# A change to a kernel

A Trainium2 kernel in raw Bass for eight cores. Each change is traced through the code before it is run; then its result is given, and at the end why.

## The inputs

From the reference program:

~~~python
kernel_name = 'mk_recurrent_d1_jaxref_4096_8bd208'
def setup_inputs(seed: int = 0):
    np.random.seed(seed)
    _w = jnp.asarray
    def _L0_attn_setup():
        import jax, jax.numpy as jnp
        import numpy as np
        D_MODEL = 4096
        NUM_HEADS = 32
        HEAD_DIM = D_MODEL // NUM_HEADS
        Q_LAT = 12
        KV_LAT = 4
        B, S = (2, 2048)
        key = jax.random.key(seed)
        ks = jax.random.split(key, 6)
        sc = lambda fan_in: 1.0 / np.sqrt(fan_in)
        return {'x': jax.random.normal(ks[0], (B, S, D_MODEL), jnp.float32), 'Wq_d': jax.random.normal(ks[1], (D_MODEL, Q_LAT), jnp.float32) * sc(D_MODEL), 'bq_d': jnp.zeros((Q_LAT,), jnp.float32), 'W_qk': jax.random.normal(ks[2], (Q_LAT, NUM_HEADS * KV_LAT), jnp.float32) * sc(Q_LAT), 'b_qk': jnp.zeros((NUM_HEADS * KV_LAT,), jnp.float32), 'Wkv_d': jax.random.normal(ks[3], (D_MODEL, KV_LAT), jnp.float32) * sc(D_MODEL), 'bkv_d': jnp.zeros((KV_LAT,), jnp.float32), 'Wv_u': jax.random.normal(ks[4], (KV_LAT, NUM_HEADS * HEAD_DIM), jnp.float32) * sc(KV_LAT), 'bv_u': jnp.zeros((NUM_HEADS * HEAD_DIM,), jnp.float32), 'Wo': jax.random.normal(ks[5], (NUM_HEADS * HEAD_DIM, D_MODEL), jnp.float32) * sc(NUM_HEADS * HEAD_DIM), 'bo': jnp.zeros((D_MODEL,), jnp.float32)}
    _L0_attn_in = _L0_attn_setup()
    def _L0_ffn_setup():
        import jax, jax.numpy as jnp
        import numpy as np
        N_EXPERTS = 28
        TOP_K = 2
        RANK = 8
        LORA_ALPHA = 16
        SCALING = LORA_ALPHA / RANK
        TEMP = 1.0
        key = jax.random.key(seed)
        ks = jax.random.split(key, 5)
        B, S, D_IN, D_OUT = (4, 2048, 4096, 4096)
        x = jax.random.normal(ks[0], (B, S, D_IN), dtype=jnp.float32)
        base_W = jax.random.normal(ks[1], (D_OUT, D_IN), dtype=jnp.float32) * (1.0 / np.sqrt(D_IN))
        gate_W = jax.random.normal(ks[2], (N_EXPERTS, D_IN), dtype=jnp.float32) * (1.0 / np.sqrt(D_IN))
        lora_A = jax.random.normal(ks[3], (N_EXPERTS, RANK, D_IN), dtype=jnp.float32) * (1.0 / np.sqrt(D_IN))
        lora_B = jax.random.normal(ks[4], (N_EXPERTS, D_OUT, RANK), dtype=jnp.float32) * 0.01
        return {'x': x, 'base_W': base_W, 'gate_W': gate_W, 'lora_A': lora_A, 'lora_B': lora_B}
    _L0_ffn_in = _L0_ffn_setup()
    _d = {
        "L0_attn_x": _L0_attn_in["x"],
        "L0_attn_Wq_d": _L0_attn_in["Wq_d"],
        "L0_attn_bq_d": _L0_attn_in["bq_d"],
        "L0_attn_W_qk": _L0_attn_in["W_qk"],
        "L0_attn_b_qk": _L0_attn_in["b_qk"],
        "L0_attn_Wkv_d": _L0_attn_in["Wkv_d"],
        "L0_attn_bkv_d": _L0_attn_in["bkv_d"],
        "L0_attn_Wv_u": _L0_attn_in["Wv_u"],
        "L0_attn_bv_u": _L0_attn_in["bv_u"],
        "L0_attn_Wo": _L0_attn_in["Wo"],
        "L0_attn_bo": _L0_attn_in["bo"],
        "L0_ffn_base_W": _L0_ffn_in["base_W"],
        "L0_ffn_gate_W": _L0_ffn_in["gate_W"],
        "L0_ffn_lora_A": _L0_ffn_in["lora_A"],
        "L0_ffn_lora_B": _L0_ffn_in["lora_B"],
    }
    _x0 = _d["L0_attn_x"]
    _d["L0_attn_x"] = jax.random.normal(jax.random.fold_in(jax.random.key(seed), 1), (4, 2048, 4096), dtype=_x0.dtype)
    del _x0
    return _d
~~~

## The kernel

This version passes the check below.

~~~python
import math
from contextlib import ExitStack
import numpy as np
import concourse.bass as bass
import concourse.mybir as mybir
from concourse.bass_utils import run_bass_kernel_spmd
F32 = mybir.dt.float32
BF16 = mybir.dt.bfloat16
F16 = mybir.dt.float16
AF = mybir.ActivationFunctionType
ALU = mybir.AluOpType
AX = mybir.AxisListType
FULL_CFG = dict(D=4096, T=1024, H=32, DH=128, QL=12, KL=4, E=28, R=8)
def build(cfg):
    D, T, H, DH = cfg["D"], cfg["T"], cfg["H"], cfg["DH"]
    QL, KL, E, R = cfg["QL"], cfg["KL"], cfg["E"], cfg["R"]
    KT = D // 128
    NT = T // 128
    ER = E * R
    N1 = 128
    N2 = ER - N1
    CH = 512
    EPS = 1e-5
    NLA = ER + E
    NKI = KT + 2
    XR, SQR = 12, 4
    PR = 5
    F1S = 26
    STEPS = 256
    UA, UT = 4, 52
    def step(u):
        return u // 128, (u // 64) % 2, (u // 16) % 4, u % 16
    ffn_at = [[] for _ in range(STEPS)]
    for g in range(STEPS // 16):
        for i, (s0, n) in enumerate(((0, 5), (5, 5), (10, 6))):
            lo = 0
            for k in range(n):
                hi = -(-NKI * (k + 1) // n)
                ffn_at[16 * g + s0 + k].append((UA + 3 * g + i, lo, hi))
                lo = hi
    unit_end = {blk[-1][0]: u for u, blk in enumerate(ffn_at)}
    extra_at = [[] for _ in range(STEPS)]
    ends = sorted(unit_end.values())
    extra_at[6].append(("k", 0, 0))
    m_step = ends[2:2 + KT]
    for m in range(KT):
        extra_at[m_step[m]].append(("m", m, 0))
    for ph in range(3):
        extra_at[64 * (ph + 1) + 3].append(("d", ph, 0))
    for n in range(13):
        at = max(133 + 7 * n, unit_end.get(4 * n + 2, 0) + 3)
        extra_at[min(u for u in ends if u >= at and u not in (193, 194, 195))].append(("f", n, 0))
    tail = [(UT + i, []) for i in range(2 * KT - UT)]
    tail[0][1].extend([("d", 3, 0), ("f", 0, 1)])
    for i, fs in ((1, ((1, 1), (2, 1))), (2, ((3, 1), (4, 1))), (3, ((5, 1), (6, 1))), (4, ((7, 1), (8, 1))),
                  (5, ((9, 1), (10, 1))), (6, ((11, 1), (12, 1))), (7, ((13, 0), (13, 1))), (8, ((14, 0),)),
                  (9, ((14, 1),)), (10, ((15, 0),)), (11, ((15, 1),))):
        tail[i][1].extend([("f", n, c) for n, c in fs])
    order = []
    for u in range(STEPS):
        order += [("s", u, 0), ("s", u, 1)] + extra_at[u]
    for _, ex in tail:
        order += ex
    pair = {e: i for i, e in enumerate(order)}
    finals = [e for e in order if e[0] == "f"]
    fin_no = {e: i for i, e in enumerate(finals)}
    NB = sum(e[0] == "f" for u in range(STEPS) for e in extra_at[u])
    def xbuf(i):
        return (i % 2, i // 2) if i < NB else (2 + (i - NB) % 5, (i - NB) // 5)
    nc = bass.Bass("TRN2", target_bir_lowering=False)
    dx = nc.dram_tensor("xT_own", [128, KT * T], F32, kind="ExternalInput")
    dxo = nc.dram_tensor("xT_oth", [128, KT * T], F32, kind="ExternalInput")
    dlatc = nc.dram_tensor("latc", [128, KT * 16], F32, kind="ExternalInput")
    dla = nc.dram_tensor("la", [128, KT * NLA], F32, kind="ExternalInput")
    dwqk = nc.dram_tensor("wqkz", [32, 8 * 128], F32, kind="ExternalInput")
    dwvu = nc.dram_tensor("wvuz", [128, H * 32], F32, kind="ExternalInput")
    dbias = nc.dram_tensor("biasv", [128, 1], F32, kind="ExternalInput")
    dbqk = nc.dram_tensor("bqkv", [128, 8], F32, kind="ExternalInput")
    dbo = nc.dram_tensor("bo", [128, KT], F32, kind="ExternalInput")
    dsel2 = nc.dram_tensor("sel2", [128, 128], F32, kind="ExternalInput")
    dsel8 = nc.dram_tensor("sel8", [32, 8], F32, kind="ExternalInput")
    did = nc.dram_tensor("idm", [128, 128], F32, kind="ExternalInput")
    dwo = nc.dram_tensor("wol", [KT, 128, 16 * 256], F32, kind="ExternalInput")
    dbw = nc.dram_tensor("bwl", [KT, 128, NKI * 128], F32, kind="ExternalInput")
    dout = nc.dram_tensor("outT", [KT, 128, T], F32, kind="ExternalOutput")
    es = ExitStack()
    with es:
        sbw = lambda st_, name, shape, dt: st_.enter_context(nc.sbuf_tensor(name, shape, dt))
        sbuf = lambda name, shape, dt: sbw(es, name, shape, dt)
        xb = sbuf("xb", [128, KT * T], BF16)
        bwr = sbuf("bwr", [128, 2 * NKI * 128], BF16)
        q1 = sbuf("q1", [128, 8 * CH], BF16)
        ckv4 = sbuf("ckv4", [128, 2 * T], BF16)
        kaug = sbuf("kaug", [128, 16 * 56], BF16)
        rstd = sbuf("rstd", [128, T], F32)
        hg1 = sbuf("hg1", [128, T], BF16)
        hg2 = sbuf("hg2", [128, T], BF16)
        wvuz = sbuf("wvuz_b", [128, H * 32], BF16)
        id_f = sbuf("id_f", [128, 128], F32)
        id_b = sbuf("id_b", [128, 128], BF16)
        sel2 = sbuf("sel2_f", [128, 128], F32)
        sel8 = sbuf("sel8_b", [32, 8], BF16)
        onesd = sbuf("onesd", [128, 128], BF16)
        ones8 = sbuf("ones8", [128, 8], BF16)
        biasv = sbuf("biasv_f", [128, 1], F32)
        ncs = sbuf("ncs", [128, 1], F32)
        bqk = sbuf("bqk_f", [128, 8], F32)
        bqkh = sbuf("bqkh", [128, 8], F32)
        bo_f = sbuf("bo_f", [128, KT], F32)
        boh = sbuf("boh", [128, KT], F32)
        f0a = sbuf("f0a", [128, 2 * CH], F16)
        f1a = sbuf("f1a", [128, 2 * CH], F16)
        es_q = ExitStack()
        q0 = sbw(es_q, "q0", [128, 8 * CH], BF16)
        es_q.close()
        es_xr = ExitStack()
        xr = [sbw(es_xr, "xr%d" % i, [128, 2 * CH], F32) for i in range(2)]
        es1 = ExitStack()
        latw = sbw(es1, "latw", [128, KT * 128], BF16)
        xsq = sbw(es1, "xsq", [128, SQR * T], BF16)
        la = sbw(es1, "la_b", [128, KT * NLA], BF16)
        xst = sbw(es1, "xst", [128, XR * T], BF16)
        mean_f = sbw(es1, "mean_f", [128, T], F32)
        var_f = sbw(es1, "var_f", [128, T], F32)
        lat_f = sbw(es1, "lat_f", [128, T], F32)
        h1_f = sbw(es1, "h1_f", [128, T], F32)
        h2_f = sbw(es1, "h2_f", [128, T], F32)
        latc = sbw(es1, "latc_b", [128, KT * 16], BF16)
        wqkz = sbw(es1, "wqkz_b", [32, 8 * 128], BF16)
        lt_f = sbw(es1, "lt_f", [128, NT * E], F32)
        mk1 = sbw(es1, "mk1", [128, NT * E], F32)
        mk2 = sbw(es1, "mk2", [128, NT * E], F32)
        msk = sbw(es1, "msk", [128, NT * E], F32)
        gtk = sbw(es1, "gtk", [128, NT * E], F32)
        gtx = sbw(es1, "gtx", [128, NT * ER], BF16)
        mrow = sbw(es1, "mrow", [128, 6 * NT], F32)
        es1.close()
        es_tail = ExitStack()
        xr += [sbw(es_tail, "xr%d" % i, [128, 2 * CH], F32) for i in range(2, 6)]
        tbuf2 = sbw(es_tail, "tbuf2", [128, 2 * CH], F32)
        xr += [sbw(es_tail, "xr6", [128, 2 * CH], F32)]
        es_tail.close()
        es2 = ExitStack()
        wor = sbw(es2, "wor", [128, 2 * 16 * 256], BF16)
        pbuf = sbw(es2, "pbuf", [128, PR * 2 * CH], BF16)
        abuf = sbw(es2, "abuf", [128, 2 * T], BF16)
        f0b = sbw(es2, "f0b", [128, 14 * CH], F16)
        f1b = sbw(es2, "f1b", [128, (F1S - 2) * CH], F16)
        mbuf = sbw(es2, "mbuf", [128, 2 * D], BF16)
        tbuf = sbw(es2, "tbuf", [128, 2 * CH], F32)
        es2.close()
        es_xr.close()
        arena = es.enter_context(nc.psum_tensor("arena", [128, 8 * CH], F32))
        sem = lambda name: es.enter_context(nc.semaphore(name))
        d_small, d_latc, d_la, d_cst = sem("d_small"), sem("d_latc"), sem("d_la"), sem("d_cst")
        d_x = [sem("d_x%d" % i) for i in range(8)]
        d_xo = [sem("d_xo%d" % i) for i in range(XR)]
        d_bw = [sem("d_bw0"), sem("d_bw1")]
        d_wo = [sem("d_wo0"), sem("d_wo1")]
        d_xr = [sem("d_xr%d" % i) for i in range(7)]
        d_out = [sem("d_out%d" % i) for i in range(7)]
        p_cs, p_mean, p_st, p_lora, p_tr = sem("p_cs"), sem("p_mean"), sem("p_st"), sem("p_lora"), sem("p_tr")
        p_sto, p_q, p_gx, p_ka, p_ffn = sem("p_sto"), sem("p_q"), sem("p_gx"), sem("p_ka"), sem("p_ffn")
        p_sc, p_av, p_m, p_d, p_f = sem("p_sc"), sem("p_av"), sem("p_m"), sem("p_d"), sem("p_f")
        a_sq, a_sqo, a_mean, a_msq, a_ln = sem("a_sq"), sem("a_sqo"), sem("a_mean"), sem("a_msq"), sem("a_ln")
        a_rstd, a_h, a_gexp, a_q, a_exp = sem("a_rstd"), sem("a_h"), sem("a_gexp"), sem("a_q"), sem("a_exp")
        a_th = sem("a_th")
        v_one, v_latw, v_cst, v_lat, v_var = sem("v_one"), sem("v_latw"), sem("v_cst"), sem("v_lat"), sem("v_var")
        v_cen, v_ck, v_lg, v_top, v_gdel = sem("v_cen"), sem("v_ck"), sem("v_lg"), sem("v_top"), sem("v_gdel")
        v_gtx, v_hg, v_ka, v_f, v_cko = sem("v_gtx"), sem("v_hg"), sem("v_ka"), sem("v_f"), sem("v_cko")
        v_lato, v_m, v_nd, v_rec, v_a = sem("v_lato"), sem("v_m"), sem("v_nd"), sem("v_rec"), sem("v_a")
        v_w, v_u, v_o = sem("v_w"), sem("v_u"), sem("v_o")
        def bank(k, n=1):
            return arena[:, k * CH:(k + n) * CH]
        def tok(c):
            return slice(c * CH, (c + 1) * CH)
        def ktile(buf, kt, n):
            return buf[:, kt * n:(kt + 1) * n]
        def fslot(mo, c, n=1):
            s = mo % (F1S if c else 16)
            lo, hi = (f1a, f1b) if c else (f0a, f0b)
            return lo[:, s * CH:(s + n) * CH] if s < 2 else hi[:, (s - 2) * CH:(s - 2 + n) * CH]
        def pslot(u, half):
            e = (2 * u + half) % PR
            return pbuf[:, e * 2 * CH:(e + 1) * 2 * CH]
        def qslot(c, hf, i2):
            return (q1 if c else q0)[:, (hf * 4 + i2) * CH:(hf * 4 + i2 + 1) * CH]
        def mslot(m):
            return mbuf[:, (m % 2) * D + (m // 2) * 256:(m % 2) * D + (m // 2 + 1) * 256]
        def tb(i):
            return tbuf if i < NB or (i - NB) % 2 == 0 else tbuf2
        def tb_last(i):
            return None if i == 0 or i == NB + 1 else i - 1 if i <= NB else i - 2
        def x_load(g, kt):
            g.dma_start(out=ktile(xb, kt, T), in_=dx.ap()[:, kt * T:(kt + 1) * T]).then_inc(d_x[kt % 8], 16)
        def bw_load(g, mo):
            g.dma_start(out=ktile(bwr, mo % 2, NKI * 128), in_=dbw.ap()[mo]).then_inc(d_bw[mo % 2], 16)
        def wo_load(g, m):
            g.dma_start(out=ktile(wor, m % 2, 16 * 256), in_=dwo.ap()[m]).then_inc(d_wo[m % 2], 16)
        def prog_gpsimd(g):
            g.dma_start(out=latc[:, :], in_=dlatc.ap()).then_inc(d_latc, 16)
            for kt in range(KT):
                if kt >= 8:
                    g.wait_ge(d_x[kt % 8], 16 * (kt // 8))
                x_load(g, kt)
            for i in range(4):
                w = KT // 4 * NLA
                g.dma_start(out=la[:, i * w:(i + 1) * w], in_=dla.ap()[:, i * w:(i + 1) * w]).then_inc(d_la, 16)
            g.dma_start(out=wqkz[:, :], in_=dwqk.ap()).then_inc(d_cst, 16)
            g.dma_start(out=id_b[:, :], in_=did.ap()).then_inc(d_cst, 16)
            g.dma_start(out=sel8[:, :], in_=dsel8.ap()).then_inc(d_cst, 16)
            bw_load(g, 0)
            bw_load(g, 1)
            for kt in range(KT):
                if kt >= XR:
                    g.wait_ge(p_sto, kt - XR + 1)
                g.dma_start(out=ktile(xst, kt % XR, T), in_=dxo.ap()[:, kt * T:(kt + 1) * T]
                            ).then_inc(d_xo[kt % XR], 16)
            g.dma_start(out=wvuz[:, :], in_=dwvu.ap()).then_inc(d_cst, 16)
            g.wait_ge(p_ffn, 2)
            bw_load(g, 2)
            g.wait_ge(p_sto, KT)
            g.wait_ge(v_cko, 4)
            g.wait_ge(v_ka, 1)
            wo_load(g, 0)
            wo_load(g, 1)
            used = [(-1, 0, 3)] + [(unit_end[2 * mo - 3], 0, mo) for mo in range(4, UT // 2)]
            used += [(m_step[m - 2], 1, m) for m in range(2, KT)]
            used += [(unit_end.get(2 * mo - 3, STEPS + mo), 0, mo) for mo in range(UT // 2, KT)]
            for _, what, n in sorted(used):
                if what == 0:
                    g.wait_ge(p_ffn, 2 * n - 2)
                    bw_load(g, n)
                else:
                    g.wait_ge(p_m, n - 1)
                    wo_load(g, n)
        def ffn_mm(t, unit, ki, k):
            mo, c = divmod(unit, 2)
            w = ktile(bwr, mo % 2, NKI * 128)[:, ki * 128:(ki + 1) * 128]
            if ki < KT:
                x = ktile(xb, ki, T)[:, tok(c)]
            elif ki == KT:
                x = hg1[:, tok(c)]
            else:
                w, x = w[0:N2], hg2[0:N2, tok(c)]
            return t.matmul(bank(k), w, x, start=(ki == 0), stop=(ki == NKI - 1), skip_group_check=True)
        def ffn_block(t, unit, lo, hi):
            mo = unit // 2
            if lo == 0:
                t.wait_ge(d_bw[mo % 2], 16 * (mo // 2 + 1))
                t.wait_ge(v_f, unit)
            for ki in range(lo, hi):
                mm = ffn_mm(t, unit, ki, 7)
            if hi == NKI:
                mm.then_inc(p_ffn, 1)
        def pair_free(t, e):
            i = pair[e]
            if i < 3:
                if i == 0:
                    t.wait_ge(a_q, 16)
                elif i == 1:
                    t.wait_ge(v_f, 3)
                else:
                    t.wait_ge(v_lato, 2)
                return
            kind, n, h = order[i - 3]
            if kind == "s":
                t.wait_ge(a_exp, 2 * n + h + 1)
            elif kind == "k":
                t.wait_ge(v_ka, 2)
            elif kind == "m":
                t.wait_ge(v_m, n + 1)
            elif kind == "d":
                t.wait_ge(v_rec, n + 1)
            else:
                t.wait_ge(v_u, 2 * fin_no[order[i - 3]] + 2)
        def pair_bank(e, b):
            return bank(2 * (pair[e] % 3) + b)
        def extra_mms(t, e):
            kind, n, c = e
            if kind == "k":
                t.wait_ge(v_cko, 4)
                pair_free(t, e)
                for kt in range(8):
                    mm = t.matmul(pair_bank(e, 0)[:, kt * 8:(kt + 1) * 8], ckv4[0:32, T + kt * 128:T + (kt + 1) * 128],
                                  sel8[:, :], start=True, stop=True, skip_group_check=True)
                mm.then_inc(p_ka, 1)
            elif kind == "m":
                t.wait_ge(d_wo[n % 2], 16 * (n // 2 + 1))
                if n == 0:
                    t.wait_ge(d_cst, 16 * 4)
                pair_free(t, e)
                for i2 in range(4):
                    for j in range(4):
                        h = (n % 2) * 16 + i2 * 4 + j
                        mm = t.matmul(pair_bank(e, 0)[32 * j:32 * j + 32, 0:256], wvuz[:, h * 32:(h + 1) * 32],
                                      ktile(wor, n % 2, 16 * 256)[:, (i2 * 4 + j) * 256:(i2 * 4 + j + 1) * 256],
                                      start=(i2 == 0), stop=(i2 == 3), skip_group_check=True)
                mm.then_inc(p_m, 1)
            elif kind == "d":
                t.wait_ge(v_nd, n + 1)
                pair_free(t, e)
                t.matmul(pair_bank(e, 0), sel2[:, :], tbuf[:, 0:CH], start=True, stop=True,
                         skip_group_check=True).then_inc(p_d, 1)
            else:
                t.wait_ge(v_a, 2 * c + 2)
                t.wait_ge(v_m, 2 * n + 2)
                pair_free(t, e)
                for b in range(2):
                    for hf in range(2):
                        mm = t.matmul(pair_bank(e, b), mbuf[:, hf * D + (2 * n + b) * 128:hf * D + (2 * n + b + 1) * 128],
                                      abuf[:, hf * T + c * CH:hf * T + (c + 1) * CH],
                                      start=(hf == 0), stop=(hf == 1), skip_group_check=True)
                mm.then_inc(p_f, 1)
        def scores(t, u):
            c, hf, i2, kt = step(u)
            if u == 0:
                t.wait_ge(v_ck, 2)
            if u == 8:
                t.wait_ge(v_cko, 4)
            for j in range(4):
                if j % 2 == 0:
                    pair_free(t, ("s", u, j // 2))
                mm = t.matmul(pair_bank(("s", u, j // 2), j % 2), ckv4[32 * j:32 * j + 6, kt * 128:(kt + 1) * 128],
                              qslot(c, hf, i2)[32 * j:32 * j + 6, :], start=True, stop=True, skip_group_check=True)
                if j % 2 == 1:
                    mm.then_inc(p_sc, 1)
        def av(t, u):
            c, hf, i2, kt = step(u)
            first, last = u % 64 == 0, u % 64 == 63
            if u == 0:
                t.wait_ge(v_ka, 1)
            if u == 8:
                t.wait_ge(v_ka, 2)
            if first and u > 0:
                t.wait_ge(v_nd, u // 64)
            t.wait_ge(a_exp, 2 * u + 2)
            for j in range(4):
                mm = t.matmul(bank(6)[32 * j:32 * j + 32, :], kaug[:, kt * 56 + 24 - 8 * i2:kt * 56 + 56 - 8 * i2],
                              pslot(u, j // 2)[:, (j % 2) * CH:(j % 2 + 1) * CH],
                              start=first, stop=last, skip_group_check=True)
            mm.then_inc(p_av, 1)
        def prog_tensor(t):
            t.wait_ge(v_one, 2)
            t.wait_ge(v_latw, 6)
            for kt in range(KT):
                mm = t.matmul(bank(6)[:, 0:8], ktile(latw, kt, 128), ones8[:, :],
                              start=(kt == 0), stop=(kt == KT - 1), skip_group_check=True)
            mm.then_inc(p_cs, 1)
            for kt in range(KT):
                t.wait_ge(d_x[kt % 8], 16 * (kt // 8 + 1))
                s0, s1 = kt == 0, kt == KT - 1
                for c in range(2):
                    mm = t.matmul(bank(c), onesd[:, :], ktile(xb, kt, T)[:, tok(c)], start=s0, stop=s1,
                                  skip_group_check=True)
                if s1:
                    mm.then_inc(p_mean, 1)
                for c in range(2):
                    t.matmul(bank(4 + c), ktile(latw, kt, 128), ktile(xb, kt, T)[:, tok(c)], start=s0, stop=s1,
                             skip_group_check=True)
                t.wait_ge(a_sq, kt + 1)
                for c in range(2):
                    mm = t.matmul(bank(2 + c), onesd[:, :], ktile(xsq, kt % SQR, T)[:, tok(c)], start=s0, stop=s1,
                                  skip_group_check=True)
                mm.then_inc(p_st, 1)
            t.wait_ge(d_la, 16 * 4)
            t.wait_ge(d_bw[0], 16)
            t.wait_ge(a_mean, 1)
            t.wait_ge(v_var, 1)
            for kt in range(KT):
                t.wait_ge(v_cen, kt + 1)
                w = ktile(la, kt, NLA)
                for c in range(2):
                    t.matmul(bank(2 + c), w[:, 0:N1], ktile(xb, kt, T)[:, tok(c)], start=(kt == 0), stop=(kt == KT - 1),
                             skip_group_check=True)
                for c in range(2):
                    mm = t.matmul(bank(c)[0:NLA - N1, :], w[:, N1:NLA], ktile(xb, kt, T)[:, tok(c)],
                                  start=(kt == 0), stop=(kt == KT - 1), skip_group_check=True)
                if kt == KT - 1:
                    mm.then_inc(p_lora, 1)
                ffn_mm(t, 0, kt, 7)
            units = [(1, ki, 2) for ki in range(KT)] + [(2, ki, 3) for ki in range(KT)]
            units_late = [(un, ki, k) for un, k in ((0, 7), (1, 2), (2, 3)) for ki in (KT, KT + 1)]
            units_late += [(3, ki, 7) for ki in range(NKI)]
            t.wait_ge(a_h, 1)
            done = 0
            for o in range(KT):
                if o < 18:
                    upto = -(-len(units) * (o + 1) // 18)
                    for un, ki, k in units[done:upto]:
                        if un == 2 and ki == 0:
                            t.wait_ge(d_bw[1], 16)
                        ffn_mm(t, un, ki, k)
                    done = upto
                else:
                    if o == 18:
                        t.wait_ge(v_hg, 4)
                        done = 0
                    upto = -(-len(units_late) * (o - 17) // 18)
                    for un, ki, k in units_late[done:upto]:
                        if un == 3 and ki == 0:
                            t.wait_ge(v_f, 1)
                        mm = ffn_mm(t, un, ki, k)
                        if ki == NKI - 1:
                            mm.then_inc(p_ffn, 1)
                    done = upto
                if o == 1:
                    t.wait_ge(v_lg, 1)
                    for tt in range(NT):
                        mm = t.transpose(bank(6)[:, tt * E:(tt + 1) * E], lat_f[0:E, tt * 128:(tt + 1) * 128],
                                         id_f[0:E, 0:E])
                    mm.then_inc(p_tr, 1)
                if o >= 2 and (o - 2) % 3 == 0 and o < 26:
                    n = (o - 2) // 3
                    if n == 0:
                        t.wait_ge(d_cst, 16 * 3)
                        t.wait_ge(v_ck, 2)
                        t.wait_ge(a_h, 2)
                        t.wait_ge(v_lg, 1)
                    else:
                        t.wait_ge(a_q, 2 * n)
                    for c in range(2):
                        mm = t.matmul(bank(c), wqkz[:, n * 128:(n + 1) * 128], ckv4[0:32, tok(c)], start=True, stop=True,
                                      skip_group_check=True)
                    mm.then_inc(p_q, 1)
                if o in (9, 11, 13, 15):
                    n = (o - 9) // 2
                    blk, c = divmod(n, 2)
                    if n == 0:
                        t.wait_ge(v_gtx, 1)
                    else:
                        t.wait_ge(v_hg, n)
                    w = (N1, N2)[blk]
                    for i in range(4):
                        tt = 4 * c + i
                        mm = t.matmul(bank(6)[0:w, i * 128:(i + 1) * 128],
                                      gtx[:, tt * ER + blk * N1:tt * ER + blk * N1 + w], id_b[:, :],
                                      start=True, stop=True, skip_group_check=True)
                    mm.then_inc(p_gx, 1)
                if o == 19:
                    for kt in range(8):
                        mm = t.matmul(bank(6)[:, kt * 8:(kt + 1) * 8], ckv4[0:32, kt * 128:(kt + 1) * 128], sel8[:, :],
                                      start=True, stop=True, skip_group_check=True)
                    mm.then_inc(p_ka, 1)
                if o == 0:
                    t.wait_ge(v_lat, 1)
                t.wait_ge(d_xo[o % XR], 16 * (o // XR + 1))
                t.wait_ge(a_sqo, o + 1)
                for c in range(2):
                    xo = ktile(xst, o % XR, T)[:, tok(c)]
                    s0, s1 = o == 0, o == KT - 1
                    t.matmul(bank(4 + c)[0:32, :], onesd[:, 0:32], xo, start=s0, stop=s1, skip_group_check=True)
                    t.matmul(bank(4 + c)[32:64, :], onesd[:, 0:32], ktile(xsq, o % SQR, T)[:, tok(c)], start=s0, stop=s1,
                             skip_group_check=True)
                    mm = t.matmul(bank(4 + c)[64:96, :], ktile(latw, o, 128)[:, 0:32], xo, start=s0, stop=s1,
                                  skip_group_check=True)
                mm.then_inc(p_sto, 1)
            for un, ki, k in units_late[done:]:
                mm = ffn_mm(t, un, ki, k)
            mm.then_inc(p_ffn, 1)
            for u in range(STEPS):
                for unit, lo, hi in ffn_at[u]:
                    ffn_block(t, unit, lo, hi)
                scores(t, u)
                if u >= 2:
                    av(t, u - 2)
                for e in extra_at[u]:
                    extra_mms(t, e)
            ffn_block(t, UT, 0, 10)
            av(t, STEPS - 2)
            ffn_block(t, UT, 10, 20)
            av(t, STEPS - 1)
            for unit, extras in tail:
                ffn_block(t, unit, 20 if unit == UT else 0, NKI)
                for e in extras:
                    extra_mms(t, e)
        def prog_scalar(s):
            for kt in range(KT):
                s.wait_ge(d_x[kt % 8], 16 * (kt // 8 + 1))
                if kt >= SQR:
                    s.wait_ge(p_st, kt - SQR + 1)
                s.activation(ktile(xsq, kt % SQR, T), ktile(xb, kt, T), AF.Square).then_inc(a_sq, 1)
            s.wait_ge(p_mean, 1)
            s.activation(mean_f[:, :], bank(0, 2), AF.Identity).then_inc(a_mean, 1)
            s.wait_ge(a_mean, 1)
            s.activation(var_f[:, :], mean_f[:, :], AF.Square).then_inc(a_msq, 1)
            s.wait_ge(v_var, 1)
            s.activation(var_f[:, :], var_f[:, :], AF.Ln).then_inc(a_ln, 1)
            s.wait_ge(a_ln, 1)
            s.activation(rstd[:, :], var_f[:, :], AF.Exp, scale=-0.5).then_inc(a_rstd, 1)
            def square_oth(o):
                s.wait_ge(d_xo[o % XR], 16 * (o // XR + 1))
                if o < SQR:
                    s.wait_ge(p_st, KT)
                else:
                    s.wait_ge(p_sto, o - SQR + 1)
                s.activation(ktile(xsq, o % SQR, T), ktile(xst, o % XR, T), AF.Square).then_inc(a_sqo, 1)
            for o in range(SQR):
                square_oth(o)
            s.wait_ge(p_lora, 1)
            s.activation(h1_f[:, :], bank(2, 2), AF.Identity).then_inc(a_h, 1)
            s.activation(h2_f[0:N2, :], bank(0, 2)[0:N2], AF.Identity).then_inc(a_h, 1)
            for o in range(SQR, KT):
                if o - SQR == 5:
                    s.wait_ge(v_gdel, 1)
                    s.activation(mrow[:, 5 * NT:6 * NT], mrow[:, 4 * NT:5 * NT], AF.Exp, scale=-1.0).then_inc(a_gexp, 1)
                if o - SQR >= 2 and (o - SQR - 2) % 3 == 0 and o - SQR < 26:
                    n = (o - SQR - 2) // 3
                    s.wait_ge(p_q, n + 1)
                    s.wait_ge(v_cst, 2)
                    for c in range(2):
                        s.activation(qslot(c, n // 4, n % 4), bank(c), AF.Identity, bias=bqkh[:, n:n + 1],
                                     scale=0.5).then_inc(a_q, 1)
                square_oth(o)
            s.wait_ge(p_sto, KT)
            s.wait_ge(p_tr, 1)
            s.activation(lat_f[0:32, :], bank(4, 2)[0:32], AF.Identity).then_inc(a_mean, 1)
            s.wait_ge(a_mean, 2)
            s.activation(var_f[0:32, :], lat_f[0:32, :], AF.Square).then_inc(a_msq, 1)
            s.wait_ge(v_var, 2)
            s.activation(var_f[0:32, :], var_f[0:32, :], AF.Ln).then_inc(a_ln, 1)
            s.wait_ge(a_ln, 2)
            s.activation(var_f[0:32, :], var_f[0:32, :], AF.Exp, scale=-0.5).then_inc(a_rstd, 1)
            def tanh(e):
                i = fin_no[e]
                _, n, c = e
                s.wait_ge(v_f, 2 * (2 * n + 1) + c + 1)
                if tb_last(i) is not None:
                    s.wait_ge(v_o, tb_last(i) + 1)
                s.activation(tb(i)[:, :], fslot(2 * n, c, 2), AF.Tanh, scale=0.5).then_inc(a_th, 1)
            s.wait_ge(p_lora, 1)
            for u in range(STEPS):
                for e in extra_at[u]:
                    if e[0] == "f":
                        if fin_no[e] == 0:
                            s.wait_ge(v_a, 2)
                        elif u >= 193:
                            s.wait_ge(v_a, 3)
                        tanh(e)
                for half in range(2):
                    k = 2 * u + half
                    s.wait_ge(p_sc, k + 1)
                    if k >= PR:
                        s.wait_ge(p_av, (k - PR) // 2 + 1)
                    p = 2 * (pair[("s", u, half)] % 3)
                    s.activation(pslot(u, half), bank(p, 2), AF.Exp).then_inc(a_exp, 1)
            s.wait_ge(v_a, 4)
            for _, extras in tail:
                for e in extras:
                    if e[0] == "f":
                        tanh(e)
        def centre(v, kt):
            v.tensor_tensor(ktile(xb, kt, T), ktile(xb, kt, T), mean_f[:, :], ALU.subtract).then_inc(v_cen, 1)
        def ffn_out(v, unit, k=7):
            mo, c = divmod(unit, 2)
            v.wait_ge(p_ffn, unit + 1)
            v.tensor_tensor(fslot(mo, c), bank(k), rstd[:, tok(c)], ALU.mult).then_inc(v_f, 1)
        def keys_rows(v, n, src):
            kg = kaug.ap().rearrange("p (g c) -> p g c", g=16)
            v.wait_ge(p_ka, n + 1)
            v.tensor_copy(kg[:, 8 * n:8 * n + 8, 24:32], src[:, 0:64].rearrange("p (g c) -> p g c", g=8)).then_inc(v_ka, 1)
        def av_out(v, ph):
            v.wait_ge(p_av, 64 * (ph + 1))
            if ph >= 2:
                v.wait_ge(v_o, NB if ph == 3 else sum(e[0] == "f" for u in range(193) for e in extra_at[u]))
            v.tensor_copy(tbuf[:, 0:CH], bank(6)).then_inc(v_nd, 1)
        def extra_out(v, e):
            kind, n, c = e
            src = bank(2 * (pair[e] % 3))
            if kind == "k":
                keys_rows(v, 1, src)
            elif kind == "m":
                v.wait_ge(p_m, n + 1)
                v.tensor_scalar(mslot(n), src[:, 0:256], 0.5, None, ALU.mult).then_inc(v_m, 1)
            elif kind == "d":
                v.wait_ge(p_d, n + 1)
                v.reciprocal(tbuf[:, CH:2 * CH], src).then_inc(v_rec, 1)
                v.wait_ge(v_rec, n + 1)
                c_, hf = divmod(n, 2)
                v.tensor_tensor(abuf[:, hf * T + c_ * CH:hf * T + (c_ + 1) * CH], tbuf[:, 0:CH], tbuf[:, CH:2 * CH],
                                ALU.mult).then_inc(v_a, 1)
            else:
                i = fin_no[e]
                w = tb(i)
                v.wait_ge(a_th, i + 1)
                v.scalar_tensor_tensor(w[:, :], w[:, :], 1.0, fslot(2 * n, c, 2), ALU.add, ALU.mult).then_inc(v_w, 1)
                v.wait_ge(p_f, i + 1)
                v.wait_ge(v_w, i + 1)
                for b in range(2):
                    wb = w[:, b * CH:(b + 1) * CH]
                    v.scalar_tensor_tensor(wb, bank(2 * (pair[e] % 3) + b), boh[:, 2 * n + b:2 * n + b + 1], wb,
                                           ALU.add, ALU.mult).then_inc(v_u, 1)
                v.wait_ge(v_u, 2 * i + 2)
                k, used = xbuf(i)
                v.wait_ge(d_xr[k], 16 * (used + 1))
                v.tensor_tensor(xr[k][:, :], w[:, :], xr[k][:, :], ALU.add).then_inc(v_o, 1)
        def prog_vector(v):
            v.memset(onesd[:, :], 1.0 / D).then_inc(v_one, 1)
            v.memset(ones8[:, :], 1.0).then_inc(v_one, 1)
            v.memset(latw[:, :], 0.0).then_inc(v_latw, 1)
            v.wait_ge(v_latw, 1)
            v.wait_ge(d_latc, 16)
            lw = latw.ap().rearrange("p (g c) -> p g c", g=KT)
            lc = latc.ap().rearrange("p (g c) -> p g c", g=KT)
            for j in range(4):
                v.tensor_copy(lw[:, :, 32 * j:32 * j + KL], lc[:, :, 0:KL]).then_inc(v_latw, 1)
            v.tensor_copy(lw[:, :, 8:8 + QL], lc[:, :, KL:16]).then_inc(v_latw, 1)
            v.memset(kaug[:, :], 0.0).then_inc(v_cst, 1)
            v.wait_ge(d_small, 16 * 5)
            v.tensor_scalar(bqkh[:, :], bqk[:, :], 0.5, None, ALU.mult).then_inc(v_cst, 1)
            v.tensor_scalar(boh[:, :], bo_f[:, :], 0.5, None, ALU.mult).then_inc(v_cst, 1)
            v.wait_ge(p_cs, 1)
            v.tensor_scalar(ncs[:, :], bank(6)[:, 0:1], -1.0, None, ALU.mult).then_inc(v_cst, 1)
            v.wait_ge(v_cst, 4)
            v.wait_ge(a_mean, 1)
            v.wait_ge(p_st, KT)
            v.scalar_tensor_tensor(lat_f[:, :], mean_f[:, :], ncs[:, 0:1], bank(4, 2), ALU.mult, ALU.add).then_inc(v_lat, 1)
            v.wait_ge(a_msq, 1)
            v.scalar_tensor_tensor(var_f[:, :], bank(2, 2), EPS, var_f[:, :], ALU.add, ALU.subtract).then_inc(v_var, 1)
            for kt in range(8):
                centre(v, kt)
            v.wait_ge(a_rstd, 1)
            v.wait_ge(v_lat, 1)
            v.tensor_tensor(lat_f[:, :], lat_f[:, :], rstd[:, :], ALU.mult).then_inc(v_ck, 1)
            v.wait_ge(v_ck, 1)
            v.tensor_scalar(ckv4[:, 0:T], lat_f[:, :], biasv[:, 0:1], None, ALU.add).then_inc(v_ck, 1)
            for kt in range(8, KT):
                centre(v, kt)
            v.wait_ge(p_lora, 1)
            v.wait_ge(v_ck, 2)
            v.tensor_tensor(lat_f[0:E, :], bank(0, 2)[96:96 + E], rstd[96:96 + E, :], ALU.mult).then_inc(v_lg, 1)
            v.wait_ge(p_tr, 1)
            v.tensor_copy(lt_f[:, :], bank(6)[:, 0:NT * E]).then_inc(v_top, 1)
            g3 = lambda b: b.ap().rearrange("p (t e) -> p t e", t=NT)
            row = lambda k: mrow[:, k * NT:(k + 1) * NT]
            spread = lambda k: row(k).unsqueeze(2).to_broadcast([128, NT, E])
            v.wait_ge(v_top, 1)
            v.reduce_max(row(0), g3(lt_f), axis=AX.X).then_inc(v_top, 1)
            v.wait_ge(v_top, 2)
            v.tensor_tensor(g3(mk1), g3(lt_f), spread(0), ALU.is_equal).then_inc(v_top, 1)
            v.wait_ge(v_top, 3)
            v.scalar_tensor_tensor(msk[:, :], mk1[:, :], -1e30, lt_f[:, :], ALU.mult, ALU.add).then_inc(v_top, 1)
            v.wait_ge(v_top, 4)
            v.reduce_max(row(1), g3(msk), axis=AX.X).then_inc(v_top, 1)
            v.wait_ge(v_top, 5)
            v.tensor_tensor(row(4), row(0), row(1), ALU.subtract).then_inc(v_gdel, 1)
            v.tensor_tensor(g3(mk2), g3(msk), spread(1), ALU.is_equal).then_inc(v_top, 1)
            v.wait_ge(a_gexp, 1)
            v.tensor_scalar(row(4), row(5), 1.0, None, ALU.add).then_inc(v_top, 1)
            v.wait_ge(v_top, 7)
            v.reciprocal(row(2), row(4)).then_inc(v_top, 1)
            v.wait_ge(v_top, 8)
            v.tensor_scalar(row(3), row(2), -2.0, 2.0, ALU.mult, ALU.add).then_inc(v_top, 1)
            v.scalar_tensor_tensor(g3(msk), g3(mk1), 2.0, spread(2), ALU.mult, ALU.mult).then_inc(v_top, 1)
            v.wait_ge(v_top, 10)
            v.tensor_tensor(g3(mk2), g3(mk2), spread(3), ALU.mult).then_inc(v_top, 1)
            v.wait_ge(v_top, 11)
            v.tensor_tensor(gtk[:, :], mk2[:, :], msk[:, :], ALU.add).then_inc(v_top, 1)
            v.wait_ge(v_top, 12)
            v.tensor_copy(gtx.ap().rearrange("p (a r) -> p a r", r=R),
                          gtk.ap().unsqueeze(2).to_broadcast([128, NT * E, R])).then_inc(v_gtx, 1)
            v.wait_ge(a_h, 2)
            for n in range(4):
                blk, c = divmod(n, 2)
                hg, hf, w = ((hg1, h1_f, N1), (hg2, h2_f, N2))[blk]
                v.wait_ge(p_gx, n + 1)
                v.tensor_tensor(hg[0:w, tok(c)], bank(6)[0:w], hf[0:w, tok(c)], ALU.mult).then_inc(v_hg, 1)
            ffn_out(v, 0, 7)
            keys_rows(v, 0, bank(6))
            ffn_out(v, 1, 2)
            ffn_out(v, 2, 3)
            v.wait_ge(p_sto, KT)
            v.wait_ge(a_msq, 2)
            v.scalar_tensor_tensor(var_f[0:32, :], bank(4, 2)[32:64], EPS, var_f[0:32, :], ALU.add,
                                   ALU.subtract).then_inc(v_var, 1)
            v.scalar_tensor_tensor(h1_f[0:32, :], lat_f[0:32, :], ncs[0:32, 0:1], bank(4, 2)[64:96], ALU.mult,
                                   ALU.add).then_inc(v_lato, 2)
            v.wait_ge(a_rstd, 2)
            v.wait_ge(v_lato, 2)
            v.tensor_tensor(h1_f[0:32, :], h1_f[0:32, :], var_f[0:32, :], ALU.mult).then_inc(v_lato, 1)
            v.wait_ge(v_lato, 3)
            v.tensor_scalar(ckv4[0:32, T:2 * T], h1_f[0:32, :], biasv[0:32, 0:1], None, ALU.add).then_inc(v_cko, 1)
            for j in range(1, 4):
                v.tensor_scalar(ckv4[32 * j:32 * j + 6, T:2 * T], h1_f[0:6, :], biasv[0:6, 0:1], None,
                                ALU.add).then_inc(v_cko, 1)
            ffn_out(v, 3, 7)
            for u in range(STEPS):
                for unit, lo, hi in ffn_at[u]:
                    if hi == NKI:
                        ffn_out(v, unit)
                if u >= 2 and (u - 2) % 64 == 63:
                    av_out(v, (u - 2) // 64)
                for e in extra_at[u]:
                    extra_out(v, e)
            av_out(v, 3)
            for unit, extras in tail:
                ffn_out(v, unit)
                for e in extras:
                    extra_out(v, e)
        def prog_sync(sy):
            for src, dst in ((did, id_f), (dsel2, sel2), (dbias, biasv), (dbqk, bqk), (dbo, bo_f)):
                sy.dma_start(out=dst[:, :], in_=src.ap()).then_inc(d_small, 16)
            def out_tiles(dram, e):
                _, n, c = e
                return dram.rearrange("m p t -> p m t")[:, 2 * n:2 * n + 2, tok(c)]
            def pair3(i):
                return xr[xbuf(i)[0]].ap().rearrange("p (m t) -> p m t", m=2)
            def res_load(i):
                _, n, c = finals[i]
                k, used = xbuf(i)
                if used > 0:
                    sy.wait_ge(d_out[k], 16 * used)
                sy.dma_start(out=pair3(i), in_=dx.ap().rearrange("p (m t) -> p m t", m=KT)[:, 2 * n:2 * n + 2, tok(c)]
                             ).then_inc(d_xr[k], 16)
            def out_store(i):
                sy.wait_ge(v_o, i + 1)
                sy.dma_start(out=out_tiles(dout.ap(), finals[i]), in_=pair3(i)).then_inc(d_out[xbuf(i)[0]], 16)
            sy.wait_ge(p_sc, STEPS)
            res_load(0)
            res_load(1)
            for i in range(NB):
                out_store(i)
                if i + 2 < NB:
                    res_load(i + 2)
            sy.wait_ge(p_m, KT)
            for i in range(NB, NB + 4):
                res_load(i)
            sy.wait_ge(p_av, STEPS)
            res_load(NB + 4)
            for i in range(NB, len(finals)):
                out_store(i)
                if i >= NB + 2 and i + 3 < len(finals):
                    res_load(i + 3)
            for k in range(7):
                sy.wait_ge(d_out[k], 16 * (1 + max(xbuf(i)[1] for i in range(len(finals)) if xbuf(i)[0] == k)))
        with nc.Block() as block:
            block.gpsimd(prog_gpsimd)
            block.tensor(prog_tensor)
            block.scalar(prog_scalar)
            block.vector(prog_vector)
            block.sync(prog_sync)
    return nc
def _host_layouts(cfg, inputs):
    D, T, H, DH = cfg["D"], cfg["T"], cfg["H"], cfg["DH"]
    QL, KL, E, R = cfg["QL"], cfg["KL"], cfg["E"], cfg["R"]
    KT = D // 128
    ER = E * R
    f32 = np.float32
    C = lambda a: np.ascontiguousarray(a, dtype=f32)
    ptile = lambda a: C(np.asarray(a).reshape(KT, 128, -1).transpose(1, 0, 2).reshape(128, -1))
    w = {}
    w["latc"] = ptile(np.concatenate([inputs["L0_attn_Wkv_d"], inputs["L0_attn_Wq_d"]], axis=1))
    lat = np.asarray(inputs["L0_ffn_lora_A"]).reshape(ER, D).T
    w["la"] = ptile(np.concatenate([lat, np.asarray(inputs["L0_ffn_gate_W"]).T], axis=1))
    wqk = np.asarray(inputs["L0_attn_W_qk"]).reshape(QL, 2, 4, 4, KL)
    bqk = np.asarray(inputs["L0_attn_b_qk"]).reshape(2, 4, 4, KL)
    wqkz = np.zeros((32, 8, 4, 32), f32)
    wqkz[8:8 + QL, :, :, 0:KL] = wqk.reshape(QL, 8, 4, KL)
    w["wqkz"] = wqkz.reshape(32, 8 * 128)
    bqkv = np.zeros((4, 32, 8), f32)
    bqkv[:, 0:KL, :] = bqk.reshape(8, 4, KL).transpose(1, 2, 0)
    w["bqkv"] = bqkv.reshape(128, 8)
    biasv = np.zeros((4, 32), f32)
    biasv[:, 0:KL] = np.asarray(inputs["L0_attn_bkv_d"])[None, :]
    biasv[:, 4:6] = 1.0
    biasv[0, 8:8 + QL] = np.asarray(inputs["L0_attn_bq_d"])
    w["biasv"] = biasv.reshape(128, 1)
    wvu = np.asarray(inputs["L0_attn_Wv_u"]).reshape(KL, 2, 4, 4, DH)
    bv = np.asarray(inputs["L0_attn_bv_u"]).reshape(2, 4, 4, DH)
    wvuz = np.zeros((DH, 2, 4, 4, 32), f32)
    for i in range(4):
        wvuz[:, :, i, :, 8 * i:8 * i + KL] = wvu[:, :, i].transpose(3, 1, 2, 0)
        wvuz[:, :, i, :, 8 * i + KL] = bv[:, i].transpose(2, 0, 1)
    w["wvuz"] = wvuz.reshape(DH, H * 32)
    w["bo"] = C(np.asarray(inputs["L0_attn_bo"]).reshape(KT, 128).T)
    sel2 = np.zeros((128, 128), f32)
    sel2[8 * (np.arange(128) // 8) + KL, np.arange(128)] = 1.0
    w["sel2"] = sel2
    sel8 = np.zeros((32, 8), f32)
    sel8[np.arange(KL), np.arange(KL)] = 1.0
    sel8[KL, KL:8] = 1.0
    w["sel8"] = sel8
    w["idm"] = np.eye(128, dtype=f32)
    wo = np.asarray(inputs["L0_attn_Wo"]).reshape(2, 16, DH, D // 256, 256)
    w["wol"] = C(wo.transpose(3, 0, 2, 1, 4).reshape(KT, DH, 16 * 256))
    bw = np.asarray(inputs["L0_ffn_base_W"]).reshape(KT, 128, KT, 128).transpose(0, 3, 2, 1)
    lbt = np.zeros((256, D), f32)
    lbt[0:ER] = np.asarray(inputs["L0_ffn_lora_B"]).transpose(0, 2, 1).reshape(ER, D)
    lbt = lbt.reshape(2, 128, KT, 128).transpose(2, 1, 0, 3)
    w["bwl"] = C(np.concatenate([bw, lbt], axis=2).reshape(KT, 128, (KT + 2) * 128))
    return w
def kernel(**inputs):
    cfg = FULL_CFG
    D, T = cfg["D"], cfg["T"]
    KT = D // 128
    x = np.asarray(inputs["L0_attn_x"], dtype=np.float32)
    B, S, _ = x.shape
    n_cores = 8
    w = _host_layouts(cfg, inputs)
    feat = lambda a: np.ascontiguousarray(a.T.reshape(KT, 128, T).transpose(1, 0, 2).reshape(128, KT * T))
    nc = build(cfg)
    in_maps = []
    for c in range(n_cores):
        b, q = c // 2, c % 2
        m = dict(w)
        m["xT_own"] = feat(x[b, q * T:(q + 1) * T, :])
        m["xT_oth"] = feat(x[b, (1 - q) * T:(2 - q) * T, :])
        in_maps.append(m)
    res = run_bass_kernel_spmd(nc, in_maps, core_ids=list(range(n_cores)))
    out = np.empty((B, S, D), dtype=np.float32)
    for c in range(n_cores):
        b, q = c // 2, c % 2
        out[b, q * T:(q + 1) * T, :] = res.results[c]["outT"].reshape(D, T).T
    return out
~~~

## The check

Each version is built for the chip and then run in the instruction-level simulator with its race detector on. The run must end, and the outputs must be finite and agree with the reference within bounds. A version can fail by a data race, a semaphore race, a deadlock, NaN or inf, wrong values, a read of memory that it has not written, or a refusal by the build. The simulator fills memory that was never written with NaN and refuses most reads of bytes that still belong to an earlier tile.

## Change 1, to the kernel above

~~~diff
--- before.py
+++ after.py
@@ -47,13 +47,14 @@
         extra_at[m_step[m]].append(("m", m, 0))
     for ph in range(3):
         extra_at[64 * (ph + 1) + 3].append(("d", ph, 0))
+    f_step = [u for u in range(136, STEPS) if u % 16 in (7, 12) and not 193 <= u <= 199][:12] + [252]
     for n in range(13):
-        at = max(133 + 7 * n, unit_end.get(4 * n + 2, 0) + 3)
-        extra_at[min(u for u in ends if u >= at and u not in (193, 194, 195))].append(("f", n, 0))
+        extra_at[f_step[n]].append(("f", n, 0))
+        assert f_step[n] > max(unit_end.get(4 * n + 2, 0), m_step[2 * n + 1]) + 1
     tail = [(UT + i, []) for i in range(2 * KT - UT)]
-    tail[0][1].extend([("d", 3, 0), ("f", 0, 1)])
-    for i, fs in ((1, ((1, 1), (2, 1))), (2, ((3, 1), (4, 1))), (3, ((5, 1), (6, 1))), (4, ((7, 1), (8, 1))),
-                  (5, ((9, 1), (10, 1))), (6, ((11, 1), (12, 1))), (7, ((13, 0), (13, 1))), (8, ((14, 0),)),
+    tail[0][1].append(("d", 3, 0))
+    for i, fs in ((1, ((0, 1), (1, 1))), (2, ((2, 1), (3, 1))), (3, ((4, 1), (5, 1))), (4, ((6, 1), (7, 1))),
+                  (5, ((8, 1), (9, 1))), (6, ((10, 1), (11, 1))), (7, ((12, 1), (13, 0))), (8, ((13, 1), (14, 0))),
                   (9, ((14, 1),)), (10, ((15, 0),)), (11, ((15, 1),))):
         tail[i][1].extend([("f", n, c) for n, c in fs])
     order = []
@@ -169,7 +170,7 @@
         v_cen, v_ck, v_lg, v_top, v_gdel = sem("v_cen"), sem("v_ck"), sem("v_lg"), sem("v_top"), sem("v_gdel")
         v_gtx, v_hg, v_ka, v_f, v_cko = sem("v_gtx"), sem("v_hg"), sem("v_ka"), sem("v_f"), sem("v_cko")
         v_lato, v_m, v_nd, v_rec, v_a = sem("v_lato"), sem("v_m"), sem("v_nd"), sem("v_rec"), sem("v_a")
-        v_w, v_u, v_o = sem("v_w"), sem("v_u"), sem("v_o")
+        v_w, v_u, v_o, v_dc = sem("v_w"), sem("v_u"), sem("v_o"), sem("v_dc")
         def bank(k, n=1):
             return arena[:, k * CH:(k + n) * CH]
         def tok(c):
@@ -271,7 +272,7 @@
             elif kind == "m":
                 t.wait_ge(v_m, n + 1)
             elif kind == "d":
-                t.wait_ge(v_rec, n + 1)
+                t.wait_ge(v_dc, n + 1)
             else:
                 t.wait_ge(v_u, 2 * fin_no[order[i - 3]] + 2)
         def pair_bank(e, b):
@@ -530,13 +531,13 @@
                 s.activation(tb(i)[:, :], fslot(2 * n, c, 2), AF.Tanh, scale=0.5).then_inc(a_th, 1)
             s.wait_ge(p_lora, 1)
             for u in range(STEPS):
-                for e in extra_at[u]:
-                    if e[0] == "f":
-                        if fin_no[e] == 0:
-                            s.wait_ge(v_a, 2)
-                        elif u >= 193:
-                            s.wait_ge(v_a, 3)
-                        tanh(e)
+                if u + 1 in f_step:
+                    n = f_step.index(u + 1)
+                    if n == 0:
+                        s.wait_ge(v_a, 2)
+                    elif u >= 193:
+                        s.wait_ge(v_a, 3)
+                    tanh(("f", n, 0))
                 for half in range(2):
                     k = 2 * u + half
                     s.wait_ge(p_sc, k + 1)
@@ -574,7 +575,9 @@
                 v.tensor_scalar(mslot(n), src[:, 0:256], 0.5, None, ALU.mult).then_inc(v_m, 1)
             elif kind == "d":
                 v.wait_ge(p_d, n + 1)
-                v.reciprocal(tbuf[:, CH:2 * CH], src).then_inc(v_rec, 1)
+                v.tensor_copy(tbuf[:, CH:2 * CH], src).then_inc(v_dc, 1)
+                v.wait_ge(v_dc, n + 1)
+                v.reciprocal(tbuf[:, CH:2 * CH], tbuf[:, CH:2 * CH]).then_inc(v_rec, 1)
                 v.wait_ge(v_rec, n + 1)
                 c_, hf = divmod(n, 2)
                 v.tensor_tensor(abuf[:, hf * T + c_ * CH:hf * T + (c_ + 1) * CH], tbuf[:, 0:CH], tbuf[:, CH:2 * CH],
~~~

### Trace

1. The diff, hunk by hunk.
 - Hunk 1: the in-loop finals ("f", n, 0) move to a list `f_step`, with an assert. In the tail, ("f", 0, 1) leaves `tail[0]` for `tail[1]`, and the later finals shift to match. This touches `order`, `pair`, `finals`, `NB`, the `f0*`/`f1*` slots, `tbuf`, `xr` and the PSUM bank pairs.
 - Hunk 2: new semaphore `v_dc`.
 - Hunk 3: `pair_free` for kind "d" waits on `v_dc` instead of `v_rec`.
 - Hunk 4: ScalarE issues the tanh of a final one step earlier, at `f_step - 1`.
 - Hunk 5: the "d" output first copies its bank to `tbuf[:, CH:2*CH]`, then takes the reciprocal in place.

2. `f_step` by hand. From 136, the steps with u % 16 in (7, 12), without 193 to 199, are 140, 151, 156, 167, 172, 183, 188, 204, 215, 220, 231, 236; then 252 is added. That is 13 entries, so `NB` = 13 as before. `xbuf`, `tb` and `tb_last` keep their shape.

3. Does the assert hold? Unit 4+3g+i ends at step 16g + (4, 9, 15)[i]. For n=0, unit 2 is absent, giving 0, and `m_step[1]` = ends[3] = 20; 140 > 21. For n=6, unit 26 (22 = 3*7+1) ends at 121 and `m_step[13]` = ends[15] = 84; 188 passes. For n=12, unit 50 ends at 249 and `m_step[25]` = ends[27] = 148; 252 > 250. The build gets past the assert.

4. Can the early tanh deadlock? At n=12, ScalarE at u=251 waits `v_f` >= 51, which is unit 50, finished by TensorE at 249. Of ScalarE's work, TensorE there needs only what earlier steps have already issued. It also waits `v_o` >= 12, the final at 236, whose bank pair again needs exponentials no later than 236. At n=7, u=203 waits `v_a` >= 3, from the "d" at 195, and `av_out(2)` needs `p_av` 192, which arrives by step 193. No cycle appears.

5. Is `tbuf` safe around `av_out`? At u=193 it waits `v_o` for the finals below step 193: 140 to 188, seven of them. The seventh's tanh runs at u=187 and the eighth's at u=203, behind `v_a` 3. `av_out(3)` waits `v_o` 13. The first tanh, u=139, waits `v_a` 2, whose "d" is at 131. The line `elif u >= 193` still catches every tanh after phase 2.

6. "d" output. VectorE may read PSUM and write SBUF, so `tensor_copy` is legal, and the reciprocal has one SBUF input. `v.wait_ge(v_dc, n + 1)` separates the copy from the in-place reciprocal; a semaphore is one of the cures that the Trainium skill's Vector engine page names for a stale same-engine read-after-write. The bank pair is released after its last read, at `v_dc`. The second half of `tbuf` belongs to no live final then: phases 0 and 1 come before the first, phase 2 after `v_o` 7, phase 3 after `v_o` 13. Closed.

7. c=0 slots: `f0` holds mo % 16. Unit 32 (mo=16, slot 0) ends at 153, and final 0 runs at 140. Unit 36 (mo=18, slot 2) ends at 175; final 1 is at 151. Unit 40 (mo=20) ends at 196; final 2 is at 156. Unit 44 ends at 217; final 3 is at 167. Unit 48 ends at 239; final 4 is at 172. Units 52, 56 and 60 are in the tail; finals 5, 6 and 7 are at 183, 188 and 204. Every c=0 slot is read before it is reused.

8. c=1 slots: `s = mo % (F1S if c else 16)` with F1S = 26. Unit 53 is mo=26, c=1, hence slot 0. The final ("f", 0, 1) reads `fslot(0, 1, 2)`, slots 0 and 1. The tail runs `(UT + i, ...)`, so `tail[1]` is unit 53, and VectorE executes `ffn_out(v, unit)` before the extras. Earlier, ("f", 0, 1) sat in `tail[0]`, so VectorE had finished with slot 0 before unit 53 was written. It now sits in `tail[1]`, after that write. Slot 0 is overwritten with unit 53 before VectorE's `scalar_tensor_tensor(w, w, 1.0, fslot(0, 1, 2), ...)` reads it.

9. Is ScalarE's tanh of slot 0 ordered with that write? For i=13 ScalarE waits `v_f` >= 2*(2*0+1)+1+1 = 4, `v_o` >= 13 and `v_a` >= 4. None of these refers to unit 53, whose output makes `v_f` 54. In the other direction, `ffn_out(53)` waits only `p_ffn` >= 54, and TensorE's block for 53 waits `d_bw[0]` and `v_f` >= 53. Does `d_bw` or `p_ffn` chain back to `a_th`? The `bw_load` for unit 53 waits on `p_ffn` and stands behind GpSimd's earlier waits, `p_m` among them, none of which reaches this tanh, and TensorE reaches unit 53 after `tail[0]`, which now holds only the "d"; the final in `tail[1]` comes after the block. So after `v_a` 4 the tanh read of `f1a` slot 0 and the VectorE write of it run with nothing between them. VectorE meets `a_th` 14 only later, in `extra_out`.

10. Effect on values. The tanh may well run first in time, since unit 53 still has 34 matmuls to do. The product nevertheless uses the overwritten slot 0, so rows of mo=0, c=1 come out finite and wrong. The race comes earlier than the comparison.

11. Remaining c=1 slots. Unit 55 (mo=27, slot 1) is `tail[3]`, after ("f", 0, 1). Unit 57 (mo=28, slot 2) is `tail[5]` and ("f", 1, 1) is in `tail[1]`. Unit 61 (slot 4) is `tail[9]` and ("f", 2, 1) is in `tail[2]`. These are safe; only slot 0 is hit.

12. Tail readiness and count. ("f", 13, 0) needs unit 54 and sits with unit 59; ("f", 14, 0) needs 58 and sits with 60; ("f", 15, 1) needs 63 and sits with 63. The tail holds 19 finals, 32 in all. No hang is seen here.

13. Forecast: the run should proceed through the loop and be stopped in the tail by an unordered pair: ScalarE's tanh reading `f1a` slot 0 against VectorE's `ffn_out(53)` writing it. No wait orders the two on any schedule. Wrong values would follow if the race went unreported.

Verdict before the run: it fails with a data race (chance of passing: 3 in 100).

### Result

The version failed with a data race.

~~~text
RaceCondition: Single-core race (core 0)
WRITE(f1a) without proper synchronization with prior op READ(f1a) which is Activation instruction #617, but this WRITE is only synchronized with Activation instructions through #616.
Prior Instruction I-8837 : ACT Activation out=[dt.float32@tbuf_set:[[1024, 128], [1, 1024]]] in=[dt.float16@f1a_set:[[1024, 128], [1, 1024]], 0, 0.5, 0] func=ActivationFunctionType.Tanh  update:S[a_th]++1
Current Instruction I-9328 : DVE TensorTensor out=[dt.float16@f1a_set:[[1024, 128], [1, 512]]] in=[dt.float32@arena_set+3584:[[4096, 128], [1, 512]], dt.float32@rstd_set+512:[[1024, 128], [1, 512]]] op=AluOpType.mult  update:S[v_f]++1
~~~

## Trying a fix

Steps 8 and 9 found this fault. Activation #617 is the tanh of `("f", 0, 1)` reading `f1a` from slot 0; the reported WRITE is `ffn_out(53)`, 512 columns from arena column 3584, bank 7. A repair must put VectorE's wait for `a_th` 14 before that write, so this final belongs in `tail[0]`.

~~~diff
--- before.py
+++ after.py
@@ -53,6 +53,6 @@
         assert f_step[n] > max(unit_end.get(4 * n + 2, 0), m_step[2 * n + 1]) + 1
     tail = [(UT + i, []) for i in range(2 * KT - UT)]
-    tail[0][1].append(("d", 3, 0))
-    for i, fs in ((1, ((0, 1), (1, 1))), (2, ((2, 1), (3, 1))), (3, ((4, 1), (5, 1))), (4, ((6, 1), (7, 1))),
+    tail[0][1].extend([("d", 3, 0), ("f", 0, 1)])
+    for i, fs in ((1, ((1, 1),)), (2, ((2, 1), (3, 1))), (3, ((4, 1), (5, 1))), (4, ((6, 1), (7, 1))),
                   (5, ((8, 1), (9, 1))), (6, ((10, 1), (11, 1))), (7, ((12, 1), (13, 0))), (8, ((13, 1), (14, 0))),
                   (9, ((14, 1),)), (10, ((15, 0),)), (11, ((15, 1),))):
~~~

In `tail[0]` VectorE waits `a_th` 14 before it reaches `ffn_out(53)`, so both slot-0 reads precede the write. The sequence in `order` is unchanged, hence also bank pairs, `fin_no`, `xbuf` and `tb`. TensorE's final needs only `v_a` 4, from the "d" just before it, so no cycle arises. The remaining risk is a later tail fault hidden by this one; the other reused slots are written after their finals, which makes it small. Chance of passing: 94 in 100.

The patched version passed the check.

The run confirms the cure: the tail finals and the rest of the change pass together in the simulator; the patched version was not run on a chip. The part given up is the overlap of unit 53's matmuls with the last "d". The try's "must" is too strong: with `F1S` = 28 the slot of unit 53 would be 26, and slot 0 would next be written by unit 57 in `tail[5]`. That ring needs room, however. The buffers live in the loop already take about 211,600 bytes of a partition by their declared shapes, and 2,048 more would pass the roughly 208 KiB that the Trainium skill's SBUF page gives as usable, so another buffer would have to shrink. The forecast's "needs only `v_a` 4" is false: TensorE also waits `v_m` 2 and, through `pair_free`, `a_exp` 511.

## Why change 1 failed

Counting `prog_scalar` gives 91 activations before the loop, 512 exponentials and 13 in-loop tanhs, 616 in all, so the next one is the first tail tanh. The rule is in the code: a ring slot may be rewritten only after its last reader, and here only the place in VectorE's program holds that. Before the change the `a_th` wait stood in `tail[0]`. A chip would be harmed: VectorE's own order overwrites slot 0 before `scalar_tensor_tensor` reads it, whichever way the tanh falls.

The trace in hindsight. Steps 8 and 9 decided it, and they hold. Recounted: the assert's 20, 121, 84, 249 and 148; the slot writes at 153, 175, 196, 217 and 239; `v_f` 51, 4 and 54; seven finals below 193; 19 finals in the tail. All hold.

The first result settles step 9's question whether `p_ffn`, `d_bw` or `v_f` reaches back to the tanh: synchronization stops one activation short. The wrong product of step 10 was never compared with the reference. The patched version keeps the `v_dc` copy and the earlier tanh, so its pass clears steps 4 to 6 for the simulator only.

To carry over. When a consumer of a ring slot moves later in a schedule, recompute which producer next writes that slot, and check that the write is still ordered after every read of it. A read on the writing engine must come earlier in its program and be covered by a wait or an explicit drain, as it is here by VectorE's wait on `v_w`; a read on another engine must be covered by a wait before the write, directly or through a chain of other waits.
